# Skipping the expert product for list tiles past the used count, with a third row in the tile table

A Trainium2 kernel in raw Bass, reviewed for correctness before it was run.

## The reference

~~~python
import numpy as np
import jax
import jax.numpy as jnp
def _softmax(x, axis=-1):
    return jax.nn.softmax(x, axis=axis)
def _gelu(x):
    return jax.nn.gelu(x, approximate=True)
def _silu(x):
    return jax.nn.silu(x)
def _sigmoid(x):
    return jax.nn.sigmoid(x)
def _layernorm(x, axis=-1, eps=1e-05):
    m = jnp.mean(x, axis=axis, keepdims=True)
    v = jnp.var(x, axis=axis, keepdims=True)
    return (x - m) / jnp.sqrt(v + eps)
def _scatter_add(tgt, idx, src, axis=0):
    return tgt.at[idx].add(src)
def _segment_sum(src, seg, n):
    return jax.ops.segment_sum(src, seg, n)
kernel_name = 'mk_adaln_ffn_d2_seqx_r8_b57a33'
def setup_inputs(seed: int=0):
    np.random.seed(seed)
    _w = jnp.asarray
    def _rec_inputs():
        import jax
        import jax.numpy as jnp
        _rk = jax.random.key(seed)
        x = -0.000125 + 0.9999 * jax.random.normal(jax.random.fold_in(_rk, 1), (128, 32, 512), jnp.float32)
        _lenS = 32 - jax.random.randint(jax.random.fold_in(_rk, 7), (128,), 0, max(1, 32 // 4) + 1, jnp.int32)
        _lenS2 = 32 - jax.random.randint(jax.random.fold_in(_rk, 8), (128,), 0, max(1, 32 // 4) + 1, jnp.int32)
        cond_128 = 0.0061147 + 1.02565 * jax.random.normal(jax.random.fold_in(_rk, 11), (128, 128), jnp.float32)
        fside_S_0 = -0.022604 + 0.987366 * jax.random.normal(jax.random.fold_in(_rk, 12), (32,), jnp.float32)
        return (x, cond_128, fside_S_0)
    x, cond_128, fside_S_0 = _rec_inputs()
    def _L0_cond_setup():
        import jax, jax.numpy as jnp
        import numpy as np
        from jax import lax
        N, C_IN, L = (32, 32, 512)
        C_OUT, K, GROUPS = (32, 9, 4)
        C_DIM, PAD, STRIDE = (128, 4, 1)
        key = jax.random.key(seed)
        k1, k2, k3, k4, k5 = jax.random.split(key, 5)
        x = jax.random.normal(k1, (N, C_IN, L), dtype=jnp.float32)
        c = jax.random.normal(k2, (N, C_DIM), dtype=jnp.float32)
        weight = jax.random.normal(k3, (C_OUT, C_IN // GROUPS, K), dtype=jnp.float32)
        c_weight = jax.random.normal(k4, (C_OUT, C_DIM), dtype=jnp.float32)
        bias = jax.random.normal(k5, (C_OUT,), dtype=jnp.float32)
        return {'x': x, 'c': c, 'weight': weight, 'c_weight': c_weight, 'bias': bias}
    _L0_cond_all = _L0_cond_setup()
    _L0_cond_in = {k: v for k, v in _L0_cond_all.items() if k in ('weight', 'c_weight')}
    del _L0_cond_all
    def _L0_ffn_setup():
        import jax, jax.numpy as jnp
        import numpy as np
        TOP_K = 2
        key = jax.random.key(seed)
        k0, k1, k2 = jax.random.split(key, 3)
        B, S, D, H, E = (4, 256, 512, 512, 8)
        sc = 1.0 / np.sqrt(D).astype(np.float32)
        x = jax.random.normal(k0, (B, S, D), dtype=jnp.float32)
        W_gate = jax.random.normal(k1, (D, E), dtype=jnp.float32) * sc
        b_gate = jnp.zeros((E,), dtype=jnp.float32)
        W_e = jax.random.normal(k2, (E, D, H), dtype=jnp.float32) * sc
        b_e = jnp.zeros((E, H), dtype=jnp.float32)
        return {'x': x, 'W_gate': W_gate, 'b_gate': b_gate, 'W_e': W_e, 'b_e': b_e}
    _L0_ffn_all = _L0_ffn_setup()
    _L0_ffn_in = {k: v for k, v in _L0_ffn_all.items() if k in ('W_gate', 'b_gate', 'W_e', 'b_e')}
    del _L0_ffn_all
    def _L1_cond_setup():
        import jax, jax.numpy as jnp
        import numpy as np
        K = 8
        T = 1.0
        D_EMBD = 128
        IN_C = 32
        OUT_C = 32
        BS = 32
        H = 512
        HID = 128
        key = jax.random.key(seed)
        ks = jax.random.split(key, 10)
        s = lambda fan_in: 1.0 / np.sqrt(fan_in)
        return {'x': jax.random.normal(ks[0], (BS, IN_C, H), dtype=jnp.float32), 'embedding': jax.random.normal(ks[1], (BS, D_EMBD), dtype=jnp.float32), 'W0': jax.random.normal(ks[2], (D_EMBD, HID), dtype=jnp.float32) * s(D_EMBD), 'b0': jnp.zeros((HID,), dtype=jnp.float32), 'W1': jax.random.normal(ks[3], (HID, HID), dtype=jnp.float32) * s(HID), 'b1': jnp.zeros((HID,), dtype=jnp.float32), 'W2': jax.random.normal(ks[4], (HID, K), dtype=jnp.float32) * s(HID), 'b2': jnp.zeros((K,), dtype=jnp.float32), 'weight': jax.random.normal(ks[5], (K, OUT_C, IN_C, 1), dtype=jnp.float32) * s(IN_C), 'bias_k': jax.random.normal(ks[6], (K, OUT_C), dtype=jnp.float32) * 0.1}
    _L1_cond_all = _L1_cond_setup()
    _L1_cond_in = {k: v for k, v in _L1_cond_all.items() if k in ('W0', 'b0', 'W1', 'b1', 'W2', 'b2', 'weight', 'bias_k')}
    del _L1_cond_all
    def _L1_ffn_setup():
        import jax, jax.numpy as jnp
        import numpy as np
        B, S, IN, OUT = (4, 256, 512, 512)
        PACK = 8
        def _dequant(qweight, scales, zeros):
            qw = jax.lax.bitcast_convert_type(qweight, jnp.uint32)
            shifts = jnp.arange(PACK, dtype=jnp.uint32) * jnp.uint32(4)
            nib = qw[:, None, :] >> shifts[None, :, None] & jnp.uint32(15)
            q = nib.reshape(-1, qw.shape[1]).astype(jnp.float32)
            return scales[:, 0][None, :] * q - zeros[:, 0][None, :]
        key = jax.random.key(seed)
        k1, k2, k3, k4, k5 = jax.random.split(key, 5)
        x = jax.random.normal(k1, (B, S, IN), dtype=jnp.float32)
        qweight = jax.random.randint(k2, (IN // PACK, OUT), 0, 2147483647, dtype=jnp.int32)
        scales = jax.random.uniform(k3, (OUT, 1), dtype=jnp.float32, minval=0.005, maxval=0.02)
        zeros = jax.random.uniform(k4, (OUT, 1), dtype=jnp.float32, minval=0.0, maxval=0.15)
        bias = jax.random.normal(k5, (OUT,), dtype=jnp.float32) * 0.02
        return {'x': x, 'qweight': qweight, 'scales': scales, 'zeros': zeros, 'bias': bias}
    _L1_ffn_all = _L1_ffn_setup()
    _L1_ffn_in = {k: v for k, v in _L1_ffn_all.items() if k in ('qweight', 'scales', 'zeros', 'bias')}
    del _L1_ffn_all
    return {'x': x, 'cond_128': cond_128, 'fside_S_0': fside_S_0, 'L0_cond_weight': _L0_cond_in['weight'], 'L0_cond_c_weight': _L0_cond_in['c_weight'], 'L0_ffn_W_gate': _L0_ffn_in['W_gate'], 'L0_ffn_b_gate': _L0_ffn_in['b_gate'], 'L0_ffn_W_e': _L0_ffn_in['W_e'], 'L0_ffn_b_e': _L0_ffn_in['b_e'], 'L1_cond_W0': _L1_cond_in['W0'], 'L1_cond_b0': _L1_cond_in['b0'], 'L1_cond_W1': _L1_cond_in['W1'], 'L1_cond_b1': _L1_cond_in['b1'], 'L1_cond_W2': _L1_cond_in['W2'], 'L1_cond_b2': _L1_cond_in['b2'], 'L1_cond_weight': _L1_cond_in['weight'], 'L1_cond_bias_k': _L1_cond_in['bias_k'], 'L1_ffn_qweight': _L1_ffn_in['qweight'], 'L1_ffn_scales': _L1_ffn_in['scales'], 'L1_ffn_zeros': _L1_ffn_in['zeros'], 'L1_ffn_bias': _L1_ffn_in['bias']}
def reference(x, cond_128, fside_S_0, L0_cond_weight, L0_cond_c_weight, L0_ffn_W_gate, L0_ffn_b_gate, L0_ffn_W_e, L0_ffn_b_e, L1_cond_W0, L1_cond_b0, L1_cond_W1, L1_cond_b1, L1_cond_W2, L1_cond_b2, L1_cond_weight, L1_cond_bias_k, L1_ffn_qweight, L1_ffn_scales, L1_ffn_zeros, L1_ffn_bias):
    import jax
    import jax.numpy as jnp
    def _L0_cond_ref(x, c, weight, c_weight, bias):
        import jax, jax.numpy as jnp
        import numpy as np
        from jax import lax
        N, C_IN, L = (32, 32, 512)
        C_OUT, K, GROUPS = (32, 9, 4)
        C_DIM, PAD, STRIDE = (128, 4, 1)
        out = lax.conv_general_dilated(x, weight, window_strides=(STRIDE,), padding=[(PAD, PAD)], dimension_numbers=('NCH', 'OIH', 'NCH'), feature_group_count=GROUPS)
        ctx = jnp.einsum('nd,od->no', c, c_weight)
        out = out + ctx[:, :, None] + bias[None, :, None]
        return out
    def _L0_ffn_ref(x, W_gate, b_gate, W_e, b_e):
        import jax, jax.numpy as jnp
        import numpy as np
        TOP_K = 2
        logits = x @ W_gate + b_gate
        _, top_idx = jax.lax.top_k(logits, TOP_K)
        y_all = jax.nn.relu(jnp.einsum('bsd,edh->bseh', x, W_e) + b_e)
        y = jnp.take_along_axis(y_all, top_idx[..., None], axis=2)
        return y.mean(axis=2)
    def _L1_cond_ref(x, embedding, W0, b0, W1, b1, W2, b2, weight, bias_k):
        import jax, jax.numpy as jnp
        import numpy as np
        K = 8
        T = 1.0
        D_EMBD = 128
        IN_C = 32
        OUT_C = 32
        BS = 32
        H = 512
        HID = 128
        h = jax.nn.gelu(embedding @ W0 + b0, approximate=False)
        h = jax.nn.gelu(h @ W1 + b1, approximate=False)
        att = jax.nn.softmax((h @ W2 + b2) / T, axis=-1)
        agg_w = jnp.einsum('bk,koi->boi', att, weight[..., 0])
        agg_b = att @ bias_k
        out = jnp.einsum('boi,bih->boh', agg_w, x) + agg_b[:, :, None]
        return out
    def _L1_ffn_ref(x, qweight, scales, zeros, bias):
        import jax, jax.numpy as jnp
        import numpy as np
        B, S, IN, OUT = (4, 256, 512, 512)
        PACK = 8
        def _dequant(qweight, scales, zeros):
            qw = jax.lax.bitcast_convert_type(qweight, jnp.uint32)
            shifts = jnp.arange(PACK, dtype=jnp.uint32) * jnp.uint32(4)
            nib = qw[:, None, :] >> shifts[None, :, None] & jnp.uint32(15)
            q = nib.reshape(-1, qw.shape[1]).astype(jnp.float32)
            return scales[:, 0][None, :] * q - zeros[:, 0][None, :]
        W = _dequant(qweight, scales, zeros)
        out = jnp.einsum('bsi,io->bso', x, W) + bias
        return out
    x = x + _L0_ffn_ref(_L0_cond_ref(x, cond_128, L0_cond_weight, L0_cond_c_weight, fside_S_0), L0_ffn_W_gate, L0_ffn_b_gate, L0_ffn_W_e, L0_ffn_b_e)
    x = x + _L1_ffn_ref(_L1_cond_ref(x, cond_128, L1_cond_W0, L1_cond_b0, L1_cond_W1, L1_cond_b1, L1_cond_W2, L1_cond_b2, L1_cond_weight, L1_cond_bias_k), L1_ffn_qweight, L1_ffn_scales, L1_ffn_zeros, L1_ffn_bias)
    return x
_drawn_inputs = setup_inputs
def setup_inputs(seed=0):
    import zlib
    import numpy as np
    out = dict(_drawn_inputs(seed))
    spreads = {'L0_ffn_b_gate': (0.0, 2.0),
     'L0_ffn_b_e': (0.0, 2.0),
     'L1_cond_b0': (0.0, 0.1),
     'L1_cond_b1': (0.0, 0.1),
     'L1_cond_b2': (0.0, 0.1)}
    factors = {'L1_cond_bias_k': 2.823, 'L1_ffn_bias': 64.0}
    for name, (base, spread) in spreads.items():
        noise = np.random.default_rng([zlib.crc32(name.encode()), seed]).standard_normal(out[name].shape)
        drawn = base * np.exp(spread * noise) if base else spread * noise
        out[name] = jnp.asarray(drawn.astype(out[name].dtype))
    for name, factor in factors.items():
        out[name] = (out[name] * factor).astype(out[name].dtype)
    return out
~~~

## The kernel before

This version passed the check below.

Parts that the change does not touch are left out, as marked.

~~~python
from contextlib import ExitStack
import numpy as np
import concourse.bass as bass
from concourse import mybir
F32 = mybir.dt.float32
BF16 = mybir.dt.bfloat16
F32R = mybir.dt.float32r
I32 = mybir.dt.int32
U32 = mybir.dt.uint32
ALU = mybir.AluOpType
ACT = mybir.ActivationFunctionType
AX = mybir.AxisListType
P = 128
N, C, L = 128, 32, 512
SUB = P // C
NG = N // SUB
TAPS, PAD, CG = 9, 4, 8
PH = L // P
B = 32
MH = P // B
SHIFTS = 3
KW = TAPS + 2 * (PH - 1)
E = 8
REGION = P + N * C
NT = (2 * N * C - E) // P + E
U = 4
XR = 4
RK = 2 * B
def live(i, n):
    return not isinstance(i, int) or 0 <= i < n
def wait(eng, sem, value):
    if not isinstance(value, int) or value > 0:
        eng.wait_ge(sem, value)
def stepped(eng, step, first, lo, hi, last):
    assert (hi - lo) % U == 0 and lo % U == 0
    for i in range(first, lo):
        step(i, i % U)
    with eng.Fori(0, (hi - lo) // U) as k:
        base = k * U + lo
        for j in range(U):
            step(base + j, j)
    for i in range(hi, last):
        step(i, i % U)
def ring_count(i, j, ring):
    return (i - j % ring) * (16 // ring) + 16
def build_program(nc, x, cond, fside, conv_w, ctx_w, w_gate, b_gate, w_e, b_e,
                  w0, b0, w1, b1, w2, b2, mix_w, mix_b, qweight, scales, zeros, bias, out):
    ctx = ExitStack()
    with ctx:
        def sb(name, shape, dt=F32):
            return ctx.enter_context(nc.sbuf_tensor(name, shape, dt))
        def sem(name):
            return ctx.enter_context(nc.semaphore(name))
        def dram(name, shape):
            return nc.dram_tensor(name, shape, F32, kind="Internal").ap()
        lists_d = dram("lists_d", (E * REGION, L))
        result_d = dram("result_d", (NT * P, L))
        ctx_d = dram("ctx_d", (N, C))
        mixb_d = dram("mixb_d", (N, C))
        mix_d = dram("mix_d", (N, C, C))
        x_g = x.rearrange("(g s) c l -> g (s c) l", s=SUB)
        out_g = out.rearrange("(g s) c l -> g (s c) l", s=SUB)
        we = sb("we", [P, E, PH, L])
        be_bc = sb("be_bc", [P, E, L])
        ctx_bc = sb("ctx_bc", [P, N * C])
# ... lines 66 to 73 left out
        phases = sb("phases", [P, 2, SUB, P + 2])
        hT = sb("hT", [P, 2, L])
        htok = sb("htok", [P, U, L])
        ring_b = sb("ring_b", [P, 2, L])
        orow = sb("orow", [P, 2, L])
        ident = sb("ident", [P, P])
        before = sb("before", [P, P], BF16)
        ones = sb("ones", [P, P], BF16)
        wconv = sb("wconv", [P, SHIFTS, PH, C])
        wfull = sb("wfull", [C, C, KW])
        wg = sb("wg", [P, PH, P])
        bg_bc = sb("bg_bc", [P, E])
        iota_e = sb("iota_e", [P, E])
        region = sb("region", [P, E])
        lane = sb("lane", [P, 1])
        base = sb("base", [P, E])
        logit = sb("logit", [P, E])
        top = sb("top", [P, E])
        topi = sb("topi", [P, E], U32)
        chosen1 = sb("chosen1", [P, E])
        chosen = sb("chosen", [P, U, E], BF16)
        rank = sb("rank", [P, E])
        picked = sb("picked", [P, 2, E])
        expert_of = sb("expert_of", [P, NG, 2])
        row_of = sb("row_of", [P, NG, 2])
        row_i = sb("row_i", [P, U, 2], I32)
        tint = sb("tint", [P, E], I32)
        tshift = sb("tshift", [P, E], I32)
        prefix = sb("prefix", [P, 4, 2 * E])
        tstart = sb("tstart", [P, E])
        offs = sb("offs", [P, E])
        doffs = sb("doffs", [P, E])
        mask = sb("mask", [P, E])
        mprod = sb("mprod", [P, E])
        tsum = sb("tsum", [P, 4])
        used = sb("used", [P, 1])
        tab_f = sb("tab_f", [P, 2])
        tab = sb("tab", [2, P], I32)
        shift_e = sb("shift_e", [P, NG * 2])
        shift_s = sb("shift_s", [P, NG * 2])
        place_i = sb("place_i", [P, NG, 2], I32)
        gidx = sb("gidx", [P, U, 2], I32)
        cond_sb = sb("cond_sb", [N, P])
        condT = sb("condT", [P, N])
        cw_sb = sb("cw_sb", [C, P])
        cwT = sb("cwT", [P, C])
        fs_bc = sb("fs_bc", [P, C])
        ctx_sb = sb("ctx_sb", [N, C])
        w0_sb = sb("w0_sb", [P, P])
        w1_sb = sb("w1_sb", [P, P])
        w2_sb = sb("w2_sb", [P, E])
        b0_sb = sb("b0_sb", [P, 1])
        b1_sb = sb("b1_sb", [P, 1])
        b2_bc = sb("b2_bc", [P, E])
        mixb_w = sb("mixb_w", [E, C])
        g0 = sb("g0", [P, N])
        g1 = sb("g1", [P, N])
        att = sb("att", [N, E])
        att_m = sb("att_m", [N, 1])
        att_x = sb("att_x", [N, E])
        att_s = sb("att_s", [N, 1])
        att_r = sb("att_r", [N, 1])
        att_n = sb("att_n", [N, E])
        attT = sb("attT", [E, N])
        mixb_sb = sb("mixb_sb", [N, C])
        mixw_sb = ring_b[0:E, :, :].rearrange("k h n -> k (h n)")
        mix_sb = sb("mix_sb", [N, C, C])
        wsel = htok[0:C, 1:4, :].rearrange("o a (b q i) -> o (a b) q i", q=PH, i=C)
        words = sb("words", [P, L], I32)
        y_t = we[:, 0, :, :]
        part = we[:, 1, :, :]
        found = we[:, 2:4, :, :].rearrange("p e q n -> p (e q) n").rearrange("p (g k) n -> p g k n", k=2)
        high = sb("high", [P, 2, L], F32R)
        low = sb("low", [P, 2, L], F32R)
# ... lines 148 to 150 left out
        ones_r = sb("ones_r", [P, RK], F32R)
        cls_i = sb("cls_i", [P, 1], I32)
        cls_p = sb("cls_p", [P, 1])
        term = sb("term", [P, 3])
# ... lines 155 to 157 left out
        terms_w = sb("terms_w", [RK, L], F32R)
        lane_i = sb("lane_i", [P, 1], I32)
        odd_i = sb("odd_i", [P, 1], I32)
        odd = sb("odd", [P, 1])
        even = sb("even", [P, 1])
        bank = [ctx.enter_context(nc.psum_tensor(f"bank{i}", [P, 512], F32)) for i in range(8)]
        ps_ph, ps_conv, ps_tok, ps_gate, ps_rank, ps_misc = (
            bank[1], bank[2:4], bank[4], bank[5], bank[6], bank[7])
        ps_exp = bank[2:4]
        ps_w = bank[4:7]
        ps_kernels = bank[0:2]
# ... lines 169 to 217 left out
        table = sem("table")
        tab_done = sem("tab_done")
        tab_ready = sem("tab_ready")
        head_out = sem("head_out")
        place_ready = sem("place_ready")
# ... lines 223 to 227 left out
        lT_ready = sem("lT_ready")
        exp_done = sem("exp_done")
        sum_ready = sem("sum_ready")
        result_ready = sem("result_ready")
# ... lines 232 to 252 left out
        N_CONSTS = 12
        WARM_START, WARM, WARM_END = 8, 34, 42
        N_NIBBLES = 7 + 4 * 2
        N_DEQ = N_NIBBLES + 3 + 3 + 3 + 9
        CTX_FIRST = 2 * P
# ... lines 258 to 262 left out
        def pick_taps(copy, phases_of, taps_ready):
            for t in range(SHIFTS):
                for p in phases_of:
                    k0 = PH * t - p + PH - 1
                    ins = copy(wsel[:, t * PH + p, :, :], wfull[:, :, k0:k0 + PH].rearrange("o i q -> o q i"))
                ins.then_inc(taps_ready, 1)
        @block.sync
        def _(sp):
# ... lines 271 to 273 left out
            for s in range(C // CG):
                rows = slice(s * CG, (s + 1) * CG)
                sp.dma_start(wfull[rows, rows, PH - 1:PH - 1 + TAPS], conv_w[rows]).then_inc(convw_in, 16)
            for g in range(XR):
                sp.dma_start(xt[:, g, :], x_g[g]).then_inc(x_in[g], 16)
# ... lines 279 to 284 left out
            def load_we(e):
                return sp.dma_start(we[:, bass.ds(e, 1), :, :].rearrange("m a p n -> m (a p n)"),
                                    w_e[bass.ds(e, 1)].rearrange("a (m p) n -> m (a p n)", p=PH)).then_inc(we_in, 16)
            def zero_head(e):
                return sp.dma_start(lists_d[bass.ds(e * REGION, P), :], zeros_t).then_inc(head_out, 16)
            sp.wait_ge(consts, N_CONSTS)
            load_we(0)
            zero_head(0)
            with sp.Fori(0, NG // XR - 1) as k:
                for j in range(XR):
                    sp.wait_ge(xT_ready, k * XR + j + 1)
                    sp.dma_start(xt[:, j, :], x_g[bass.ds(k * XR + XR + j, 1)].rearrange("a p l -> p (a l)")).then_inc(x_in[j], 16)
                load_we(k + 1)
                zero_head(k + 1)
            sp.wait_ge(head_out, 16 * E)
            for s in scattered:
                sp.wait_ge(s, 32 * (NG // U))
            sp.wait_ge(tab_ready, 2)
            row_reg = sp.alloc_register("row_reg")
            def list_step(s, j):
                a = s + 3
                if live(a, NT):
                    ja = (j + 3) % U
                    sp.reg_load(row_reg, tab[0:1, bass.ds(a, 1)])
                    row = sp.snap(row_reg, min_val=0, max_val=E * REGION - P)
                    wait(sp, lT_ready, a - 3)
                    for mh in range(MH):
                        sp.dma_start(htok[mh * B:(mh + 1) * B, ja, :].rearrange("r (h n) -> r h n", h=MH),
                                     lists_d[bass.ds(row, P), mh * P:(mh + 1) * P].rearrange("(h r) n -> r h n", r=B)
                                     ).then_inc(list_in[ja], 16)
            stepped(sp, list_step, -3, lo2, hi2 - U, NT - 3)
            def row_step(g, j):
                a = g + 6
                if live(a, NG):
                    ja = (j + 6) % U
                    wait(sp, ya_ready, a - 3)
                    sp.dma_start(xt[:, ja, :], x_g[bass.ds(a, 1)].rearrange("a p l -> p (a l)")).then_inc(x3_in[ja], 16)
                if live(g, NG):
                    wait(sp, out_ready, g + 1)
                    sp.dma_start(out_g[bass.ds(g, 1)].rearrange("a p l -> p (a l)"), orow[:, j % 2, :]).then_inc(out_out[j % 2], 16)
            stepped(sp, row_step, -6, lo3, hi3 - U, NG)
            for s in out_out:
                sp.wait_ge(s, 16 * (NG // 2))
        @block.gpsimd
        def _(pool):
            pool.memset(ident[:, :], 0.0).then_inc(ident_ready, 1)
            pool.wait_ge(ident_ready, 1)
            pool.affine_select(out=ident[:, :], in_=ident[:, :], compare_op=ALU.not_equal, fill=1.0, base=0,
                               pattern=[[-1, P]], channel_multiplier=1).then_inc(ident_ready, 1)
            for edge in (0, P + 1):
# ... lines 335 to 337 left out
            pool.wait_ge(consts, 2)
            pool.dma_start(wg[:, :, 0:E], w_gate.rearrange("(m p) e -> m p e", p=PH)).then_inc(gate_in, 16)
            pool.affine_select(out=before[:, :], in_=before[:, :], compare_op=ALU.is_ge, fill=0.0, base=-1,
                               pattern=[[1, P]], channel_multiplier=-1).then_inc(consts, 1)
# ... lines 342 to 359 left out
            def scatter_step(g, j):
                wait(pool, tok_ready, g + 1)
                wait(pool, rowi_ready, g + 1)
                pool.sem_inc(scatter_go, 1)
                for k in range(2):
                    pool.indirect_dma_start(lists_d, bass.IndirectOffsetOnAxis(ap=row_i[:, j, k:k + 1], axis=0),
# ... lines 366 to 390 left out
        def _(act):
            act.dma_start(fs_bc[:, :], fside.rearrange("(a c) -> a c", a=1).to_broadcast((P, C))).then_inc(fs_in, 16)
            act.wait_ge(ident_ready, 2)
            act.copy(g0[:, 0:1], ident[:, 0:1])
            act.wait_ge(convw_in, 16 * (C // CG))
            pick_taps(act.copy, range(PH // 2, PH), act_taps)
            def step1(g, j):
                a = g + 1
# ... lines 399 to 404 left out
                if live(a, NG):
                    ja = (j - 1) % U
                    wait(act, tok_done, a + 1)
                    wait(act, scattered[ja], (a - ja) * (32 // U))
                    act.copy(htok[:, ja, :].rearrange("t (h p l) -> t p h l", h=MH, p=PH),
                             ps_tok[:, :].rearrange("t (p h l) -> t p h l", p=PH, h=MH)).then_inc(tok_ready, 1)
                if isinstance(g, int) and g == -1:
                    act.dma_start(bg_bc[:, :], b_gate.rearrange("(a e) -> a e", a=1).to_broadcast((P, E))).then_inc(bg_in, 16)
                    for u in range(2):
# ... lines 414 to 416 left out
                    act.dma_start(bias_bc[:, :], bias.rearrange("(a n) -> a n", a=1).to_broadcast((P, L))).then_inc(q_in, 16)
                if isinstance(g, int) and g == lo1 - 1:
                    act.dma_start(be_bc[:, :, :].rearrange("p e n -> p (e n)"),
                                  b_e.rearrange("(a e) n -> a (e n)", a=1).to_broadcast((P, E * L))).then_inc(be_in, 16)
                if isinstance(g, int) and g >= hi1:
                    if g == hi1:
                        act.wait_ge(mlp_in, 16 * 8)
                        act.wait_ge(mlp_mm, 1)
                        act.activation(g0[:, :], ps_misc[:, 0:N], ACT.Gelu, bias=b0_sb[:, 0:1]).then_inc(mlp_ev, 1)
                    if g == hi1 + 1:
                        act.wait_ge(mlp_mm, 2)
                        act.activation(g1[:, :], ps_misc[:, 0:N], ACT.Gelu, bias=b1_sb[:, 0:1]).then_inc(mlp_ev, 1)
                    if g == hi1 + 3:
                        act.wait_ge(mlp_ev, 5)
# ... lines 431 to 437 left out
            def step2(s, j):
                a = s
                if live(a, NT):
# ... lines 441 to 443 left out
                    wait(act, result_ready, a + 1)
                    act.dma_start(result_d[bass.ds(a * P, P), :], ring_b[:, j % 2, :]).then_inc(result_out[j % 2], 16)
            step2(0, 0)
            act.wait_ge(mixbd_zero, 1)
# ... lines 448 to 455 left out
            def step3(g, j):
# ... lines 457 to 473 left out
                if live(a, NG):
                    ja = (j + 5) % U
                    wait(act, gathered[ja], (a - ja) * (32 // U))
                    act.copy(gidx[:, ja, :], place_i[:, bass.ds(a, 1), :].rearrange("p a k -> p (a k)")).then_inc(gidx_ready, 1)
            act.wait_ge(place_ready, 1)
            stepped(act, step3, -5, lo3, hi3 - U, NG)
        @block.vector
        def _(dve):
            def transpose_x(a, ja):
                wait(dve, x_in[ja], ring_count(a, ja, XR))
                wait(dve, ph_done, a - 1)
                dve.transpose(ring_a[:, ja % 2, :].rearrange("m (h q i) -> m q h i", h=MH, q=PH),
                              xt[:, ja, :].rearrange("c (h l q) -> c q h l", h=MH, q=PH)).then_inc(xT_ready, 1)
            dve.memset(wfull[:, :, :], 0.0).then_inc(wfull_zero, 1)
            dve.wait_ge(condT_done, 2)
            dve.tensor_copy(condT[:, :], ps_misc[:, 0:N]).then_inc(condT_ready, 1)
            dve.tensor_copy(cwT[:, :], ps_misc[:, N:N + C]).then_inc(condT_ready, 1)
            dve.wait_ge(ctx_mm, 1)
            dve.wait_ge(fs_in, 16)
            dve.tensor_tensor(ctx_sb[:, :], ps_misc[:, 0:C], fs_bc[:, :], ALU.add).then_inc(ctx_ready, 1)
            dve.wait_ge(convw_in, 16 * (C // CG))
            pick_taps(dve.tensor_copy, range(PH // 2), dve_taps)
            transpose_x(0, 0)
            for t in range(SHIFTS):
# ... lines 498 to 508 left out
            def pick_halves():
                half = orow[:, 1, :].bitcast(I32)
                odd_part = orow[:, 0, :]
                dve.wait_ge(q_in, 16 * 5)
# ... lines 513 to 516 left out
            def nibbles(first):
                nibble = orow[:, 1, :].bitcast(I32)
                for j in (first, first + 1):
                    deq_step(dve.tensor_scalar(nibble, words[:, :], 4 * j, 15, ALU.logical_shift_right, ALU.bitwise_and))
# ... lines 521 to 551 left out
            def mix_softmax(step):
                if step == 3:
                    dve.wait_ge(mlp_mm, 3)
                    dve.tensor_tensor(att_n[:, :], ps_misc[:, 0:E], b2_bc[:, :], ALU.add).then_inc(mlp_ev, 1)
                    dve.wait_ge(mlp_ev, 3)
                    dve.tensor_reduce(att_m[:, :], att_n[:, :], AX.X, ALU.max).then_inc(mlp_ev, 1)
# ... lines 558 to 564 left out
                if step == 5:
                    dve.wait_ge(mlp_mm, 4)
                    dve.tensor_copy(attT[:, :], ps_misc[0:E, 0:N]).then_inc(mlp_ev, 1)
            def step1(g, j):
                a, b = g - 1, g - 2
                ja, jb = (j - 1) % U, (j - 2) % U
                if isinstance(g, int) and g in (0, 2):
                    dve.wait_ge(ctx_in[g // 2], 16)
                if isinstance(g, int) and g >= hi1:
                    mix_softmax(g - hi1)
                if live(g, NG):
                    wait(dve, conv_done, g + 1)
                    wait(dve, tok_done, g - 1)
                    dve.tensor_tensor(hT[:, j % 2, :].rearrange("m (p s o) -> m s p o", p=PH, s=SUB),
                                      ps_conv[j % 2][:, :].rearrange("m (s p o) -> m s p o", s=SUB, p=PH),
                                      ctx_bc[:, bass.ds(g * P, P)].rearrange("m (s a o) -> m s a o", s=SUB, a=1).to_broadcast((P, SUB, PH, C)),
                                      ALU.add).then_inc(hT_ready, 1)
                if live(g + 2, NG):
# ... lines 583 to 598 left out
                if live(b, NG):
                    for k in range(2):
                        dve.scalar_tensor_tensor(picked[:, k, :], iota_e[:, :], expert_of[:, bass.ds(b, 1), k:k + 1].rearrange("p a k -> p (a k)"),
                                                 rank[:, :], ALU.is_equal, ALU.mult,
                                                 accum_out=row_of[:, bass.ds(b, 1), k:k + 1].rearrange("p a k -> p (a k)")).then_inc(row_ready, 1)
                if live(a, NG):
                    dve.max_index(topi[:, :], top[:, :], logit[:, :]).then_inc(topi_ready, 1)
                if live(b, NG):
                    wait(dve, row_ready, 2 * b + 2)
                    wait(dve, scattered[jb], (b - jb) * (32 // U))
                    dve.tensor_scalar(row_i[:, jb, :], row_of[:, bass.ds(b, 1), :].rearrange("p a k -> p (a k)"), 0.0, None, ALU.add).then_inc(rowi_ready, 1)
                if live(a, NG):
                    wait(dve, topi_ready, a + 1)
                    dve.tensor_scalar(expert_of[:, bass.ds(a, 1), :].rearrange("p a k -> p (a k)"), topi[:, 0:2], 0.0, None, ALU.add).then_inc(expert_ready, 1)
                    wait(dve, expert_ready, a + 1)
                    e1, e2 = (expert_of[:, bass.ds(a, 1), k:k + 1].rearrange("p a k -> p (a k)") for k in range(2))
                    dve.tensor_scalar(chosen1[:, :], iota_e[:, :], e1, None, ALU.is_equal).then_inc(chosen1_ready, 1)
                    wait(dve, chosen1_ready, a + 1)
                    wait(dve, rank_done, a - 3)
                    dve.scalar_tensor_tensor(chosen[:, ja, :], iota_e[:, :], e2, chosen1[:, :], ALU.is_equal, ALU.add).then_inc(chosen_ready, 1)
            stepped(dve, step1, 0, lo1, hi1, NG + 2)
            n = [0]
            def then(*stage):
                for ins in stage:
                    ins.then_inc(table, 1)
                n[0] += len(stage)
                dve.wait_ge(table, n[0])
            dve.wait_ge(base_ready, NG)
            then(dve.scalar_tensor_tensor(tint[:, :], base[:, :], float(P - 1), region[:, :], ALU.add, ALU.subtract))
            then(dve.tensor_scalar(tshift[:, :], tint[:, :], 7, None, ALU.logical_shift_right))
            then(dve.tensor_copy(prefix[:, 0, E:], tshift[:, :]))
            for k in range(3):
                then(dve.tensor_tensor(prefix[:, k + 1, E:], prefix[:, k, E:], prefix[:, k, E - (1 << k):2 * E - (1 << k)], ALU.add))
            then(dve.tensor_tensor(tstart[:, :], prefix[:, 3, E:], prefix[:, 0, E:], ALU.subtract),
                 dve.scalar_tensor_tensor(offs[:, :], prefix[:, 3, E:], float(-P), base[:, :], ALU.mult, ALU.add),
                 dve.tensor_scalar(used[:, :], prefix[:, 3, 2 * E - 1:2 * E], lane[:, 0:1], None, ALU.is_gt))
            then(dve.tensor_copy(doffs[:, 0:1], offs[:, 0:1]),
                 dve.tensor_tensor(doffs[:, 1:E], offs[:, 1:E], offs[:, 0:E - 1], ALU.subtract),
                 dve.tensor_scalar(mask[:, :], tstart[:, :], lane[:, 0:1], None, ALU.is_le))
            then(dve.tensor_tensor(mprod[:, :], mask[:, :], doffs[:, :], ALU.mult),
                 dve.tensor_reduce(tsum[:, 1:2], mask[:, :], AX.X, ALU.add))
            then(dve.tensor_reduce(tsum[:, 0:1], mprod[:, :], AX.X, ALU.add),
                 dve.tensor_scalar(tsum[:, 3:4], tsum[:, 1:2], -1.0, None, ALU.add))
            then(dve.scalar_tensor_tensor(tsum[:, 2:3], lane[:, :], float(P), tsum[:, 0:1], ALU.mult, ALU.add))
            then(dve.tensor_scalar(tab_f[:, 0:2], tsum[:, 2:4], used[:, 0:1], None, ALU.mult))
            dve.sem_inc(tab_ready, 1)
            dve.wait_ge(tab_done, 1)
            dve.tensor_copy(tab[:, :], ps_misc[0:2, 256:256 + P]).then_inc(tab_ready, 1)
            for k in range(2):
                dve.wait_ge(mlp_mm, 5 + k)
                src = ps_kernels[k][:, :].rearrange("n (o i) -> n i o", i=C)
                ins = dve.tensor_copy(mix_sb[:, :, k * 16:k * 16 + 16], src)
                if k == 0:
                    ins.then_inc(mlp_ev, 1)
                    dve.wait_ge(mlp_mm, 7)
                    dve.tensor_copy(mixb_sb[:, :], ps_misc[:, 0:C])
                else:
                    ins.then_inc(mlp_ev, 1)
            def find_places(first, last):
                rows2 = row_of[:, :, :].rearrange("p g k -> p (g k)")
                expert2 = expert_of[:, :, :].rearrange("p g k -> p (g k)")
                for e in range(first, last):
                    if e == 0:
                        then(dve.tensor_scalar(shift_s[:, :], expert2, 0.0, offs[:, 0:1], ALU.is_equal, ALU.mult))
                    else:
                        then(dve.tensor_scalar(shift_e[:, :], expert2, float(e), offs[:, e:e + 1], ALU.is_equal, ALU.mult))
                        then(dve.tensor_tensor(shift_s[:, :], shift_s[:, :], shift_e[:, :], ALU.add))
                if last == E:
                    dve.tensor_tensor(place_i[:, :, :].rearrange("p g k -> p (g k)"), rows2, shift_s[:, :], ALU.subtract).then_inc(place_ready, 1)
            dve.wait_ge(be_in, 16)
            dve.wait_ge(head_out, 16 * E)
            dve.wait_ge(tab_ready, 2)
            def step2(s, j):
                a = s + 1
                if live(a, NT):
                    ja = (j + 1) % U
                    wait(dve, list_in[ja], (a - ja) * (64 // U) + 64)
                    wait(dve, exp_done, a - 1)
                    dve.transpose(hT[:, ja % 2, :].rearrange("m (p h r) -> m h p r", p=PH, h=MH),
                                  htok[:, ja, :].rearrange("r (h p l) -> r h p l", h=MH, p=PH)).then_inc(lT_ready, 1)
                if live(s, NT):
                    expert = dve.value_load(tab[1:2, bass.ds(s, 1)], min_val=0, max_val=E - 1)
                    wait(dve, exp_done, s + 1)
                    wait(dve, result_ready, s - 1)
                    dve.tensor_tensor(ring_a[:, j % 2, :], ps_exp[j % 2][:, :],
                                      be_bc[:, bass.ds(expert, 1), :].rearrange("p a n -> p (a n)"), ALU.add).then_inc(sum_ready, 1)
                if isinstance(s, int) and s in side_work:
                    side_work[s]()
            side_work = {1: rank_masks, 2: term_masks, 3: odd_even, 4: pick_halves,
# ... lines 688 to 725 left out
        def _(pe):
            def transpose_phases(a, ja):
                wait(pe, xT_ready, a + 1)
                wait(pe, ph_ready, a)
                for h in range(MH):
                    mm = pe.transpose(ps_ph[:, h * P:(h + 1) * P], ring_a[:, ja % 2, h * P:(h + 1) * P], ident[:, :])
                mm.then_inc(ph_done, 1)
            pe.wait_ge(ident_ready, 2)
            pe.wait_ge(cond_in, 32)
            pe.transpose(ps_misc[:, 0:N], cond_sb[:, :], ident[:, :]).then_inc(condT_done, 1)
            pe.transpose(ps_misc[:, N:N + C], cw_sb[:, :], ident[0:C, 0:C]).then_inc(condT_done, 1)
            pe.wait_ge(condT_ready, 2)
            pe.matmul(ps_misc[:, 0:C], condT[:, :], cwT[:, :], start=True, stop=True).then_inc(ctx_mm, 1)
            for _ in range(WARM_START):
                pe.transpose(bank[0][:, 0:P], ident[:, :], ident[:, :])
            for t in range(SHIFTS):
                pe.wait_ge(dve_taps, t + 1)
                pe.wait_ge(act_taps, t + 1)
                for p in range(PH):
                    mm = pe.transpose(ps_w[t][:, p * C:(p + 1) * C],
                                      wsel[:, t * PH + p, :, :].rearrange("o q i -> o (q i)"), ident[0:C, 0:C])
                mm.then_inc(wT_done, 1)
            transpose_phases(0, 0)
            for _ in range(WARM_START):
                pe.transpose(bank[0][:, 0:P], ident[:, :], ident[:, :])
            def mix_layers(step):
                if step == 0:
                    pe.wait_ge(mlp_in, 16 * 8)
                    pe.matmul(ps_misc[:, 0:N], w0_sb[:, :], condT[:, :], start=True, stop=True).then_inc(mlp_mm, 1)
                if step == 1:
                    pe.wait_ge(mlp_ev, 1)
                    pe.matmul(ps_misc[:, 0:N], w1_sb[:, :], g0[:, :], start=True, stop=True).then_inc(mlp_mm, 1)
                if step == 2:
                    pe.wait_ge(mlp_ev, 2)
                    pe.matmul(ps_misc[:, 0:E], g1[:, :], w2_sb[:, :], start=True, stop=True).then_inc(mlp_mm, 1)
                if step == 4:
                    pe.wait_ge(mlp_ev, 8)
                    pe.transpose(ps_misc[0:E, 0:N], att_n[:, :], ident[:, :]).then_inc(mlp_mm, 1)
                if step == NG + 1 - hi1:
                    pe.wait_ge(mlp_ev, 9)
                    for k in range(2):
                        pe.matmul(ps_kernels[k][:, :], attT[:, :], mixw_sb[:, k * 512:(k + 1) * 512], start=True, stop=True).then_inc(mlp_mm, 1)
                    pe.matmul(ps_misc[:, 0:C], attT[:, :], mixb_w[:, :], start=True, stop=True).then_inc(mlp_mm, 1)
            def step1(g, j):
                if live(g, NG):
                    wait(pe, ph_ready, g + 1)
                    wait(pe, hT_ready, g - 1)
                    if isinstance(g, int) and g == 0:
                        pe.wait_ge(wconv_ready, SHIFTS)
                    for s in range(SUB):
                        for t in range(SHIFTS):
                            mm = pe.matmul(ps_conv[j % 2][:, s * P:(s + 1) * P], phases[:, j % 2, s, t:t + P],
                                           wconv[:, t, :, :].rearrange("k p o -> k (p o)"),
                                           start=(t == 0), stop=(t == SHIFTS - 1))
                    mm.then_inc(conv_done, 1)
                if live(g + 1, NG):
                    transpose_phases(g + 1, j + 1)
                a = g - 2
                if live(a, NG):
                    ja = (j - 2) % U
                    wait(pe, chosen_ready, a + 1)
                    wait(pe, base_ready, a)
                    pe.matmul(ps_rank[:, 0:E], before[:, :], chosen[:, ja, :], start=True, stop=True)
                    pe.matmul(ps_rank[:, E:2 * E], ones[:, :], chosen[:, ja, :], start=True, stop=True).then_inc(rank_done, 1)
                a = g - 1
                if live(a, NG):
                    ja = (j - 1) % U
                    wait(pe, hT_ready, a + 1)
                    wait(pe, logit_ready, a)
                    if isinstance(a, int) and a == 0:
                        pe.wait_ge(gate_in, 16)
                        pe.wait_ge(consts, N_CONSTS)
                    for p in range(PH):
                        mm = pe.matmul(ps_gate[:, 0:P], hT[:, ja % 2, p * P:(p + 1) * P], wg[:, p, :],
                                       start=(p == 0), stop=(p == PH - 1))
                    mm.then_inc(gate_done, 1)
                    wait(pe, tok_ready, a)
                    for p in range(PH):
                        mm = pe.transpose(ps_tok[:, p * P:(p + 1) * P], hT[:, ja % 2, p * P:(p + 1) * P], ident[:, :])
                    mm.then_inc(tok_done, 1)
                if isinstance(g, int) and g >= hi1:
                    mix_layers(g - hi1)
            stepped(pe, step1, 0, lo1, hi1, NG + 2)
            pe.wait_ge(tab_ready, 1)
            pe.transpose(ps_misc[0:2, 256:256 + P], tab_f[:, :], ident[:, :]).then_inc(tab_done, 1)
            for _ in range(WARM):
                pe.transpose(bank[6][:, 0:P], ident[:, :], ident[:, :])
            pe.wait_ge(tab_ready, 2)
            pe.wait_ge(we_in, 16 * E)
            def step2(s, j):
                if live(s, NT):
                    expert = pe.value_load(tab[1:2, bass.ds(s, 1)], min_val=0, max_val=E - 1)
                    wait(pe, lT_ready, s + 1)
                    wait(pe, sum_ready, s - 1)
                    for p in range(PH):
                        mm = pe.matmul(ps_exp[j % 2][:, :], hT[:, j % 2, p * P:(p + 1) * P],
                                       we[:, bass.ds(expert, 1), p, :].rearrange("m a n -> m (a n)"),
                                       start=(p == 0), stop=(p == PH - 1))
                    mm.then_inc(exp_done, 1)
                if isinstance(s, int) and s == lo2 - 1:
                    pe.wait_ge(deq, N_NIBBLES + 9)
                    for q in range(4):
                        mm = pe.matmul(ps_low[0][0:RK, :], ones_r[:, :], wq[:, q, :], start=(q == 0), stop=(q == 3))
                    mm.then_inc(colsum_done, 1)
            stepped(pe, step2, 0, lo2, hi2, NT)
            pe.wait_ge(mix_in, 16 * (1 + SUB))
            pe.wait_ge(deq, N_DEQ)
            for _ in range(WARM_END):
                pe.matmul(bank[6][:, :], wq[:, 0, 0:P], wq[:, 0, :], start=True, stop=True)
            def step3(g, j):
                a = g + 1
                if live(a, NG):
                    ja = (j + 1) % U
                    wait(pe, y_ready, a + 1)
                    wait(pe, low_ready, a - 1)
                    for q in range(4):
                        mm = pe.matmul(ps_mix[ja % 2][:, q * P:(q + 1) * P], y_t[:, ja, q:L:4],
                                       mix_bd[:, bass.ds(a, 1), :].rearrange("c a t -> c (a t)"), start=True, stop=True)
                    mm.then_inc(mixed_done, 1)
                if live(g, NG):
                    wait(pe, low_ready, g + 1)
                    wait(pe, scaled_ready, g - 1)
                    for h, half in enumerate((high, low)):
                        for q in range(4):
                            mm = pe.matmul(ps_lin[j % 2][:, :], half[:, j % 2, q * P:(q + 1) * P], wq[:, q, :],
                                           start=(h == q == 0), stop=(h == 1 and q == 3))
                    mm.then_inc(lin_done, 1)
                if live(a, NG):
                    wait(pe, ysum_ready, a + 1)
                    wait(pe, tlow_ready, a - 1)
                    terms = ps_terms[ja % 2][:, 0:P]
                    pe.matmul(terms, ysum_cols[:, ja % 2, :], mix_bd[:, bass.ds(a, 1), :].rearrange("c a t -> c (a t)"), start=True, stop=False)
                    pe.matmul(terms, sel_b[:, :], mixb_row[:, bass.ds(a * P, P)], start=False, stop=True).then_inc(terms_done, 1)
                if live(g, NG):
                    wait(pe, tlow_ready, g + 1)
# ... lines 861 to 863 left out
_INS = ['x', 'cond_128', 'fside_S_0', 'L0_cond_weight', 'L0_cond_c_weight', 'L0_ffn_W_gate', 'L0_ffn_b_gate',
# ... lines 865 to 867 left out
def kernel(**inputs):
# ... lines 869 to 872 left out
    for name in _INS:
        a = np.ascontiguousarray(inputs[name])
        arrays[f"in_{name}"] = a
        args.append(nc.dram_tensor(f"in_{name}", a.shape, mybir.dt.from_np(a.dtype), kind="ExternalInput").ap())
    result = nc.dram_tensor("out", (N, C, L), F32, kind="ExternalOutput").ap()
# ... lines 878 to 881 left out
~~~

## The change

The tile list has room for NT = 71 tiles, but only the first 64 are certain to hold rows, and the data decides how many of the last seven are needed. The change carries the existing `used` flag into a third row of `tab`. For unrolled steps with `s >= SURE`, TensorE reads that flag and runs the four matmuls only if the tile is in use. Otherwise it just advances `exp_done`, so that VectorE, ScalarE and the DMA steps keep their counts.

~~~diff
--- before.py
+++ after.py
@@ -22,8 +22,9 @@
 KW = TAPS + 2 * (PH - 1)
 E = 8
 REGION = P + N * C
 NT = (2 * N * C - E) // P + E
+SURE = 2 * N * C // P
 U = 4
 XR = 4
 RK = 2 * B
 def live(i, n):
@@ -106,10 +107,10 @@
         mask = sb("mask", [P, E])
         mprod = sb("mprod", [P, E])
         tsum = sb("tsum", [P, 4])
         used = sb("used", [P, 1])
-        tab_f = sb("tab_f", [P, 2])
-        tab = sb("tab", [2, P], I32)
+        tab_f = sb("tab_f", [P, 3])
+        tab = sb("tab", [3, P], I32)
         shift_e = sb("shift_e", [P, NG * 2])
         shift_s = sb("shift_s", [P, NG * 2])
         place_i = sb("place_i", [P, NG, 2], I32)
         gidx = sb("gidx", [P, U, 2], I32)
@@ -633,8 +634,9 @@
                  dve.scalar_tensor_tensor(offs[:, :], prefix[:, 3, E:], float(-P), base[:, :], ALU.mult, ALU.add),
                  dve.tensor_scalar(used[:, :], prefix[:, 3, 2 * E - 1:2 * E], lane[:, 0:1], None, ALU.is_gt))
             then(dve.tensor_copy(doffs[:, 0:1], offs[:, 0:1]),
                  dve.tensor_tensor(doffs[:, 1:E], offs[:, 1:E], offs[:, 0:E - 1], ALU.subtract),
+                 dve.tensor_copy(tab_f[:, 2:3], used[:, :]),
                  dve.tensor_scalar(mask[:, :], tstart[:, :], lane[:, 0:1], None, ALU.is_le))
             then(dve.tensor_tensor(mprod[:, :], mask[:, :], doffs[:, :], ALU.mult),
                  dve.tensor_reduce(tsum[:, 1:2], mask[:, :], AX.X, ALU.add))
             then(dve.tensor_reduce(tsum[:, 0:1], mprod[:, :], AX.X, ALU.add),
@@ -642,9 +644,9 @@
             then(dve.scalar_tensor_tensor(tsum[:, 2:3], lane[:, :], float(P), tsum[:, 0:1], ALU.mult, ALU.add))
             then(dve.tensor_scalar(tab_f[:, 0:2], tsum[:, 2:4], used[:, 0:1], None, ALU.mult))
             dve.sem_inc(tab_ready, 1)
             dve.wait_ge(tab_done, 1)
-            dve.tensor_copy(tab[:, :], ps_misc[0:2, 256:256 + P]).then_inc(tab_ready, 1)
+            dve.tensor_copy(tab[:, :], ps_misc[0:3, 256:256 + P]).then_inc(tab_ready, 1)
             for k in range(2):
                 dve.wait_ge(mlp_mm, 5 + k)
                 src = ps_kernels[k][:, :].rearrange("n (o i) -> n i o", i=C)
                 ins = dve.tensor_copy(mix_sb[:, :, k * 16:k * 16 + 16], src)
@@ -806,9 +808,9 @@
                 if isinstance(g, int) and g >= hi1:
                     mix_layers(g - hi1)
             stepped(pe, step1, 0, lo1, hi1, NG + 2)
             pe.wait_ge(tab_ready, 1)
-            pe.transpose(ps_misc[0:2, 256:256 + P], tab_f[:, :], ident[:, :]).then_inc(tab_done, 1)
+            pe.transpose(ps_misc[0:3, 256:256 + P], tab_f[:, :], ident[:, :]).then_inc(tab_done, 1)
             for _ in range(WARM):
                 pe.transpose(bank[6][:, 0:P], ident[:, :], ident[:, :])
             pe.wait_ge(tab_ready, 2)
             pe.wait_ge(we_in, 16 * E)
@@ -816,13 +818,22 @@
                 if live(s, NT):
                     expert = pe.value_load(tab[1:2, bass.ds(s, 1)], min_val=0, max_val=E - 1)
                     wait(pe, lT_ready, s + 1)
                     wait(pe, sum_ready, s - 1)
-                    for p in range(PH):
-                        mm = pe.matmul(ps_exp[j % 2][:, :], hT[:, j % 2, p * P:(p + 1) * P],
-                                       we[:, bass.ds(expert, 1), p, :].rearrange("m a n -> m (a n)"),
-                                       start=(p == 0), stop=(p == PH - 1))
-                    mm.then_inc(exp_done, 1)
+                    def product():
+                        for p in range(PH):
+                            mm = pe.matmul(ps_exp[j % 2][:, :], hT[:, j % 2, p * P:(p + 1) * P],
+                                           we[:, bass.ds(expert, 1), p, :].rearrange("m a n -> m (a n)"),
+                                           start=(p == 0), stop=(p == PH - 1))
+                        mm.then_inc(exp_done, 1)
+                    if isinstance(s, int) and s >= SURE:
+                        in_use = pe.value_load(tab[2:3, s:s + 1], min_val=0, max_val=1)
+                        with pe.If(in_use > 0):
+                            product()
+                        with pe.Else():
+                            pe.sem_inc(exp_done, 1)
+                    else:
+                        product()
                 if isinstance(s, int) and s == lo2 - 1:
                     pe.wait_ge(deq, N_NIBBLES + 9)
                     for q in range(4):
                         mm = pe.matmul(ps_low[0][0:RK, :], ones_r[:, :], wq[:, q, :], start=(q == 0), stop=(q == 3))
~~~

## The check

The check is the build for the chip, then a run in the instruction-level simulator with its race detector on. The run must end, and the outputs must be finite and agree with the reference within bounds. The ways it can end:

A. it passes
B. a data race: two accesses to the same memory (SBUF, PSUM or DRAM) that nothing orders, a PSUM bank conflict among them
C. a semaphore race: a wait that different increments can meet, or an increment or clear that is not ordered with a wait and can change what the wait sees
D. deadlock or hang: instructions wait on each other for ever, whether the build finds the cycle, the simulator stops, or the run times out
E. NaN or inf turns up in an output or on the way
F. wrong values: finite, but they differ from the reference by more than the check allows
G. a read of memory that was never written or still holds another tile's data, or an access out of bounds
H. the build refuses the kernel: no space, an operand or instruction that the hardware rules do not allow, or a check of the builder such as low-precision accumulation
I. the chip stops the program with an error

## The review, before the run

**Sizes.** 2·N·C = 8192, so `SURE` = 64 and `NT` = 63 + 8 = 71. `stepped` requires hi2 to be a multiple of 4, so hi2 is at most 68 and steps 68 to 70 are always Python integers that take the new path. Used tiles are the sum over experts of ceil(count/128). With eight roughly uniform remainders that is about 68, and 71 would need nearly the maximum waste. The Else arm therefore almost certainly runs, at least at s = 70.

**Table row: safe.** `used` is written in one `then` stage, and that stage is waited for before `dve.tensor_copy(tab_f[:, 2:3], used[:, :])`. The copy counts itself in `then`, so it is complete before `dve.sem_inc(tab_ready, 1)`. The transpose of [128, 3] into `ps_misc[0:3, 256:384]` and the copy into `tab` [3, 128] agree in shape. Values are exactly 0 or 1, and PE reads them after `pe.wait_ge(tab_ready, 2)`.

**Count of `exp_done`: safe.** Each arm adds exactly 1, so the total remains 71 and no wait starves.

**Stale data: safe.** In a skipped step VectorE re-adds an old product from `ps_exp[j % 2]`. It is finite, was written at least two tiles earlier, and goes to result rows that no place index should name.

**Order of `exp_done`: not safe on paper.** It used to have one kind of increment: the last matmul of a tile, on completion and in program order. The Else arm adds `pe.sem_inc(exp_done, 1)`, which belongs to no matmul. The Trainium skill's page "PSUM — Partial Sum Buffer" says that sequencer-only instructions wait only for earlier engine instructions to be dispatched, so such an increment can fire while a matmul is in flight. The other visible uses, on `tab_ready` and `scatter_go`, each follow explicit waits for the work they announce. This one does not.

Let s be the first unused tile, so tile s−1 has a real product. Before its Else arm PE waits for two things:
- `wait(pe, lT_ready, s + 1)`: VectorE transposes tile s at the start of its own step s−1. That needs only `exp_done >= s - 1`, which is tile s−2.
- `wait(pe, sum_ready, s - 1)`: this covers the sum of tile s−2.

Neither covers product s−1. `value_load` and the branch read a register and the table, and no line there waits for the array.

VectorE is then at `wait(dve, exp_done, s + 1)` for its tile s−1, a wait for the value s. The count stands at s−1. Either the last matmul of tile s−1 or the bare increment of step s can raise it to s.

The window is real. Product s−1 is four fp32 matmuls of 512 columns, at least 4·512/2.4 GHz ≈ 0.85 µs with one pass each, and longer if fp32 takes several passes. PE's waits name only one VectorE sum and one transpose before it reaches the increment.

If the bare increment wins, VectorE reads `ps_exp[(s-1) % 2]` while PE still writes that bank. The transpose wait `exp_done >= a - 1` would also release `hT[ja % 2]` while product s−1 is reading it. These would be a bank conflict and wrong rows for a used tile, but the ambiguous semaphore comes first.

A repair would wait on PE for `exp_done >= s` before the bare increment, or attach the increment to an engine instruction that completes after product s−1.

**Builder.** `pe.If` / `pe.Else` on a single engine is new among the lines shown. Each step adds one short-lived register. `tab_f` grows by 4 bytes per partition. All of this looks acceptable.

**Numerics.** Used tiles are computed exactly as before.

**Least trusted place:** `pe.sem_inc(exp_done, 1)` in the Else arm. It is harmless only if something orders it after the earlier matmuls.

Chances: A 21%, B 12%, C 54%, D 2%, E 1%, F 3%, G 1%, H 5%, I 1%.

Forecast: C.

## The result

The version failed with a semaphore race.

~~~text
SemaphoreRace: DVE (I-2892) waits for semaphore $169 exp_done >= 67, which can be met by PE (I-4614) (incremented it to 67) and also by PE (I-4669) (incremented it to 68): on hardware the wait may pass after either.
~~~

## The repair

A later version passed the same check. Against the failing version:

~~~diff
--- before.py
+++ after.py
@@ -824,18 +824,19 @@
                             mm = pe.matmul(ps_exp[j % 2][:, :], hT[:, j % 2, p * P:(p + 1) * P],
                                            we[:, bass.ds(expert, 1), p, :].rearrange("m a n -> m (a n)"),
                                            start=(p == 0), stop=(p == PH - 1))
                         mm.then_inc(exp_done, 1)
                     if isinstance(s, int) and s >= SURE:
                         in_use = pe.value_load(tab[2:3, s:s + 1], min_val=0, max_val=1)
                         with pe.If(in_use > 0):
                             product()
                         with pe.Else():
+                            pe.wait_ge(exp_done, s)
                             pe.sem_inc(exp_done, 1)
                     else:
                         product()
                 if isinstance(s, int) and s == lo2 - 1:
                     pe.wait_ge(deq, N_NIBBLES + 9)
                     for q in range(4):
                         mm = pe.matmul(ps_low[0][0:RK, :], ones_r[:, :], wq[:, q, :], start=(q == 0), stop=(q == 3))
                     mm.then_inc(colsum_done, 1)
             stepped(pe, step2, 0, lo2, hi2, NT)
~~~

## Why

**The lines.** The Else arm of the new branch holds one instruction, `pe.sem_inc(exp_done, 1)`. Before the change, every increment of `exp_done` came from `mm.then_inc(exp_done, 1)`. It rode on the last matmul of a tile, so the count could reach a value only when that tile's product was complete. The bare increment belongs to no matmul, and nothing before it waits for the previous product.

**The arithmetic.** Step s raises the count from s to s+1. The increment to 67 is therefore step 66's and the increment to 68 is step 67's. The message's wait, `exp_done >= 67`, fits two VectorE waits. One is `wait(dve, exp_done, s + 1)` at s = 66, which guards the sum of tile 66. The other is `wait(dve, exp_done, a - 1)` at a = 68, which guards the transpose into the `hT` slot that tile 66 used. In code order the sum's wait comes first, in step 66. The message gives only instruction numbers, so which of the two is I-2892 is an inference.

**Why two increments can meet it.** Before its increment, PE in step 67 has passed `wait(pe, lT_ready, s + 1)`, which is 68, and `wait(pe, sum_ready, s - 1)`, which is 66. VectorE supplies the first by transposing tile 67, early in its step 66. It supplies the second with the sum of tile 65. Both come before VectorE's own wait for 67, and neither needs tile 66's product. PE may thus issue the bare increment while those four matmuls are still in flight.

The count then stands at 66, and either increment can bring it to 67. Passing this wait no longer proves that tile 66's product has landed.

That step 67 took the Else arm is also inferred. The message says only "PE (I-4669)". The repair adds its one line to the Else arm alone, and that cleared the check. Two matmul completions would have been the same pair as in the version that passed before. If step 67 was the first skipped one, 67 tiles were in use on this input.

**The repair.** `pe.wait_ge(exp_done, s)` in the Else arm is the whole of it. At s = 67, PE holds the bare increment until the count is 67, which only tile 66's product can bring about. The increment to 68 then always follows the increment to 67, so a wait for 67 is met by the product or later.

This is a cure and not a silencing, because the missing order between product and increment now exists. It cannot hang: every earlier step has already issued its increment, and the last product needs nothing further from PE. In later skipped steps the wait asks only for PE's own previous increment.

The rest of the change stands unaltered in the version that passed: the third column of `tab_f`, the third row of `tab`, the wider transpose and copy, the flag's `value_load`, and `If`/`Else`. None of it caused the fault.

**Not settled.** The run does not show that VectorE ever read an unfinished bank. The simulator's own order was 67 and then 68, and the complaint is that nothing enforces it.

## On a chip

It could do harm: "PSUM — Partial Sum Buffer" says a sequencer-only increment may fire while an earlier matmul is in flight, and that a VectorE read of a bank that TensorE is writing raises an error and returns wrong data. Whether the timing would open that window here is not shown, since VectorE's sum and transpose must first finish within the product's run time.

## The review in hindsight

The forecast and the mechanism were right. The deciding step was to ask what each PE wait before the bare increment covers: "Neither covers product s−1." From there it named the value that two increments could supply, and its first suggested repair is the line that was added.

One claim went further than its evidence: "The window is real." Only the product's length was computed, about 0.85 µs at one pass and the full clock. The other side was left uncounted. By the skill's VectorE cycle table, a 512-element sum out of PSUM takes about 0.66 µs, and a 512-element transpose at one element per cycle takes nearly as much again. On those figures a one-pass product at full clock would end before the transpose does, so an open window was not shown. The forecast did not need the claim, because a semaphore race rests on missing order and not on timing.

## What to carry to other kernels

When a skipped branch replaces an engine instruction's completion increment with a bare semaphore increment, the bare one is not ordered behind matmuls still in flight on the same engine. Look at the waits before it and ask whether any of them covers the previous increment of that semaphore. If none does, wait on the engine for the count the semaphore should already have, and only then add one. Equal totals in both arms mean that the count does not fall short, but they say nothing about order.
